# A change to a kernel

A Trainium2 kernel in Tile for eight cores. Each change is traced through the code before it is run; then its result is given, and at the end why.

## The inputs

From the reference program:

~~~python
kernel_name = 'mk_perceiver_d1_seqx_r4_b5b664'
~~~

The reference program's inputs, by name, type and shape, before any split over the cores:

~~~text
x: bfloat16 [64, 64, 256]
ctx_768: bfloat16 [64, 256, 192]
L0_xattn_Wq: bfloat16 [256, 512]
L0_xattn_Wk: bfloat16 [192, 512]
L0_xattn_Wv: bfloat16 [192, 512]
L0_xattn_Wo: bfloat16 [512, 256]
L0_xattn_bo: bfloat16 [256]
L0_attn_Wq: bfloat16 [256, 256]
L0_attn_bq: bfloat16 [256]
L0_attn_Wk: bfloat16 [256, 256]
L0_attn_bk: bfloat16 [256]
L0_attn_Wv: bfloat16 [256, 256]
L0_attn_bv: bfloat16 [256]
L0_attn_Wo: bfloat16 [256, 256]
L0_attn_bo: bfloat16 [256]
L0_attn_rw: bfloat16 [16, 16, 64]
L0_ffn_router_w: bfloat16 [256, 8]
L0_ffn_w_in: bfloat16 [8, 256, 256]
L0_ffn_b_in: bfloat16 [8, 256]
L0_ffn_w_out: bfloat16 [8, 256, 256]
L0_ffn_b_out: bfloat16 [8, 256]
~~~

## The kernel

This version passes the check below. Parts that the changes do not touch are left out, as marked.

~~~python
import concourse.bass as bass
import concourse.tile as tile
from concourse import libnrt, mybir
F32 = mybir.dt.float32
BF16 = mybir.dt.bfloat16
ALU = mybir.AluOpType
ACTF = mybir.ActivationFunctionType
AX = mybir.AxisListType
ET = mybir.EngineType
_CORES = ("core_a", "core_b", "hbm")
NT = 4
BIG = -3.0e38
def input_shard_spec():
    return {"x": (_CORES, None, None), "ctx_768": (_CORES, None, None)}
ARRIVAL = {("ctx", 0): 2650, "wk": 4200, ("x", 0): 4100, "wv": 5200, "wq": 6000, ("ctx", 1): 6600, ("x", 1): 7000,
           ("ctx", 2): 8200, ("ctx", 3): 8200, "bo": 8400, "wo": 9200, "bo2": 9400, "rw": 9600, "lb": 9800, "lWk": 10200,
           "lWq": 10600, "lWv": 11000, "bv": 11200, "lWo": 11600, "rt": 11800, "bout": 12000, ("win", 0): 13600, "bin": 14400,
           ("wout", 0): 16000, ("win", 1): 17600, ("wout", 1): 19200}
CH = {"q": (0, 8000), "c": (0, 3000, 12000, 15000), "a": (0, 3000, 12000, 15000), "l": (0, 12000), "r": (0, 12000), "e": (0, 12000)}
class Bank:
    def __init__(self, dt=F32, tag="m"):
        self.dt, self.tag, self.t = dt, tag, None
class Step:
    def __init__(self, opts, r, w, alloc, free, chain):
        self.opts, self.r, self.w, self.alloc, self.free, self.chain = opts, r, w, alloc, free, chain
        self.deps, self.users, self.end, self.rank = set(), [], None, 0.0
class Plan:
    BANKS = {"m": 7, "y": 1}
    LAT = 110.0
    def __init__(self):
        self.steps, self.writers, self.at = [], {}, {}
    def add(self, opts, r=(), w=(), alloc=(), free=(), chain=0.0):
        s = Step(opts, r, w, alloc, free, chain)
        for k in r:
            s.deps.update(self.writers.get(k, ()))
        for k in w:
            self.writers.setdefault(k, []).append(s)
        for d in s.deps:
            d.users.append(s)
        self.steps.append(s)
        return s
    def order(self):
        for s in reversed(self.steps):
            dur = min(o[0] for o in s.opts.values())
            s.rank = dur + max((u.rank + self.LAT for u in s.users), default=0.0)
        free_at = {}
        banks = {k: [0.0] * n for k, n in self.BANKS.items()}
        left, done, out = list(self.steps), set(), []
        while left:
            best = None
            for s in left:
# ... lines 52 to 62 left out
                for eng, (dur, fn) in s.opts.items():
                    start = max(ready, free_at.get(eng, 0.0))
                    key = (start, s.chain - s.rank) if len(s.opts) == 1 else (start, s.chain - s.rank + 1e-3 * dur)
                    if best is None or key < best[0]:
                        best = (key, s, eng, dur, fn, start)
            key, s, eng, dur, fn, start = best
            s.end = start + dur
            free_at[eng] = s.end
            for b in s.alloc:
                av = banks[b.tag]
# ... lines 73 to 79 left out
def kernel(tc, ins, outs):
    nc = tc.nc
    out = outs[0]
    V, S, G, P, D = nc.vector, nc.scalar, nc.gpsimd, nc.tensor, nc.sync
# ... lines 84 to 88 left out
    ):
        def bcast(nm):
            bc[nm] = cst.tile([128, 256], BF16, name="bc_" + nm)
            D.dma_start(out=bc[nm][:], in_=ins[nm][:].unsqueeze(0).to_broadcast([128, 256]))
        def load_lw(nm):
            lw[nm] = cst.tile([128, 2, 256], BF16, name="l" + nm)
            D.dma_start(out=lw[nm][:], in_=ins["L0_attn_" + nm][:, :].rearrange("(k p) e -> p k e", p=128))
        bc, lw = {}, {}
        ctx = cst.tile([128, 8, 2, 192], BF16, name="ctx")
        ctxv = ins["ctx_768"][:, :, :].rearrange("b (p u) c -> p b u c", u=2)
        x_sb = cst.tile([128, NT, 256], BF16, name="x_sb")
        xv = ins["x"][:, :, :].rearrange("(t b) i d -> (b i) t d", t=NT)
        wk_sb = cst.tile([128, 2, 512], BF16, name="wk_sb")
        wv_sb = cst.tile([128, 2, 512], BF16, name="wv_sb")
        wq_sb = cst.tile([128, 2, 512], BF16, name="wq_sb")
# ... lines 104 to 114 left out
        wo_sb = cst.tile([128, 4, 256], BF16, name="wo_sb")
        D.dma_start(out=wo_sb[:], in_=ins["L0_xattn_Wo"][:, :].rearrange("(k p) e -> p k e", p=128))
        bcast("L0_attn_bo")
        rw_sb = cst.tile([128, 2, 64], BF16, name="rw_sb")
        D.dma_start(out=rw_sb[:], in_=ins["L0_attn_rw"][:, :, :].rearrange("(m h) d f -> (h d) m f", m=2))
        lb = cst.tile([128, 2, 2], BF16, name="lb")
        for i, nm in enumerate(("bq", "bk")):
# ... lines 122 to 127 left out
        rt_sb = cst.tile([128, 2, 8], BF16, name="rt_sb")
        D.dma_start(out=rt_sb[:], in_=ins["L0_ffn_router_w"][:, :].rearrange("(k p) e -> p k e", p=128))
        bout = cst.tile([8, 256], BF16, name="bout")
        D.dma_start(out=bout[:], in_=ins["L0_ffn_b_out"][:, :])
        win = cst.tile([128, 8, 2, 256], BF16, name="win")
        wout = cst.tile([128, 8, 2, 256], BF16, name="wout")
        bin_b = cst.tile([128, 8, 2], BF16, name="bin_b")
# ... lines 135 to 139 left out
        ident = cst.tile([128, 128], BF16, name="ident")
        mhalf = cst.tile([128, NT], F32, name="mhalf")
        v_sb = cst.tile([128, 16, 8, 65], BF16, name="v_sb")
        vext = [cst.tile([128, 16, 17], BF16, name=f"vext{t}") for t in range(NT)]
        kvbd = [cst.tile([128, 2, 8, 34], BF16, name=f"kvbd{t}") for t in range(NT)]
        m8 = [(cst.tile([128, 8], F32, name=f"m8_{t}"), cst.tile([128, 14], F32, name=f"lgx{t}")) for t in range(NT)]
        sel = cst.tile([8, 8, 128], BF16, name="sel")
        par = cst.tile([128, 2], F32, name="par")
        rwbd = cst.tile([128, 2, 128], BF16, name="rwbd")
        lbf = cst.tile([128, 2, 2], F32, name="lbf")
        binf = cst.tile([128, 8, 2], F32, name="binf")
        ctxT = cst.tile([128, NT, 2, 512], BF16, name="ctxT")
        kT = cst.tile([128, NT, 4, 512], BF16, name="kT")
        xnT = kp_.tile([128, 2, 512], BF16, name="xnT")
        qT = kp_.tile([128, 4, 512], BF16, name="qT")
        xb = kp_.tile([128, NT, 256], F32, name="xb")
        x1 = kp_.tile([128, NT, 256], F32, name="x1")
        x1b = kp_.tile([128, NT, 256], F32, name="x1b")
        xn2T = kp_.tile([128, 2, 512], BF16, name="xn2T")
        rden = kp_.tile([128, NT, 8], F32, name="rden")
        x2 = kp_.tile([128, NT, 256], F32, name="x2")
        xn3T = kp_.tile([128, 2, 512], BF16, name="xn3T")
        gT = kp_.tile([8, 512], BF16, name="gT")
        osb = [kp_.tile([128, 256], BF16, name=f"osb{t}") for t in range(NT)]
        plan = Plan()
        dma = plan.at
        box = {}
        def tile_of(key, shape, dt=BF16, pool=None, tag=None, bufs=None):
            if key not in box:
                nm = "_".join(str(k) for k in key) if isinstance(key, tuple) else key
                box[key] = (pool or kp_).tile(shape, dt, name=nm, **({"tag": tag, "bufs": bufs} if tag else {}))
            return box[key]
        def claim(b):
            if b.t is None:
                b.t = ps.tile([128, 512 if b.dt is F32 else 1024], b.dt, tag=b.tag, name="bank_" + b.tag, bufs=Plan.BANKS[b.tag])
            return b.t
        def pe(dur, fn, r, w, alloc=(), free=(), chain=0.0):
            plan.add({"PE": (dur, fn)}, r, w, alloc, free, chain)
        def act(cols, fn, r, w, free=(), chain=0.0):
            plan.add({"ACT": (55 + 0.835 * cols, fn)}, r, w, (), free, chain)
        def dve(dur, fn, r, w, free=(), chain=0.0):
            plan.add({"DVE": (dur, fn)}, r, w, (), free, chain)
        def pool(dur, fn, r, w, chain=0.0):
            plan.add({"POOL": (dur, fn)}, r, w, (), (), chain)
        def evac(cols, dst, src, r, w, free=(), chain=0.0, fast=False):
            plan.add({"ACT": (55 + 0.835 * cols, lambda: S.copy(dst(), src())),
                      "DVE": ((cols / (2 if fast else 1) + 62) / 0.96, lambda: V.tensor_copy(dst(), src()))}, r, w, (), free, chain)
        SM = 80.0
        def constants():
# ... lines 189 to 191 left out
            G.affine_select(out=ident[:], in_=ident[:], compare_op=ALU.not_equal, fill=1.0, base=0,
                            pattern=[[-1, 128]], channel_multiplier=1)
            b = Bank()
            for _ in range(8):
                P.matmul(claim(b)[:], warm[:, 0:128], warm[:], start=True, stop=True)
            V.memset(mhalf[:], -0.5)
            V.memset(v_sb[:, :, :, 64:65], 1.0)
            for t in range(NT):
                V.memset(vext[t][:, :, 16:17], 1.0)
                V.memset(m8[t][0][:, 2:8], BIG)
                V.memset(m8[t][1][:, 8:14], BIG)
            for t in range(NT):
                V.memset(kvbd[t][:], 0.0)
            V.memset(sel[:], 0.0)
        def late_constants():
            def seldiag():
                G.affine_select(out=sel[:], in_=sel[:], compare_op=ALU.not_equal, fill=1.0, base=0,
                                pattern=[[-1, 8], [0, 128]], channel_multiplier=1)
            def block_rw():
                idv = ident[:].rearrange("p (a two d) -> p two a d", two=2, d=16)
                for hh in range(2):
                    V.tensor_reduce(out=par[:, hh : hh + 1], in_=idv[:, hh], axis=AX.XY, op=ALU.add)
                    V.tensor_scalar(out=rwbd[:, :, hh * 64 : hh * 64 + 64], in0=rw_sb[:], scalar1=par[:, hh : hh + 1],
                                    scalar2=None, op0=ALU.mult)
            pool(1033, seldiag, (), ["sel"])
            pool(130, lambda: G.tensor_copy(lbf[:], lb[:]), ["lb"], ["lbf"])
            pool(140, lambda: G.tensor_copy(binf[:], bin_b[:]), ["bin"], ["binf"])
            dve(560, block_rw, ["rw"], ["rwbd"])
        def layernorm(src, n, keys_in, keys_out, ch, nm):
            mv = lambda: tile_of((nm, "mv"), [128, n, 2], F32)
            rs = lambda: tile_of((nm, "rs"), [128, n], F32)
            def stats(i):
                st = tile_of((nm, "st", i), [128, 6], F32)
                V.bn_stats(out=st[:], in_=src(i))
                V.bn_aggr(out=mv()[:, i, :], in_=st[:])
            def apply(i):
                V.tensor_scalar(out=tile_of((nm, i), [128, 256])[:], in0=src(i), scalar1=mv()[:, i, 0:1],
                                scalar2=rs()[:, i : i + 1], op0=ALU.subtract, op1=ALU.mult)
            for i in range(n):
                dve(480, lambda i=i: stats(i), [keys_in[i]], [(nm, "mv")], chain=ch)
            dve(SM, lambda: V.tensor_scalar(out=rs()[:], in0=mv()[:, :, 1], scalar1=1e-5, scalar2=None, op0=ALU.add),
                [(nm, "mv")], [(nm, "var")], chain=ch)
            pool(340 + 165 * n, lambda: G.tensor_tensor(out=rs()[:], in0=rs()[:], in1=mhalf[:, 0:n], op=ALU.pow),
                 [(nm, "var")], [(nm, "rs")], chain=ch)
            for i in range(n):
                dve(256, lambda i=i: apply(i), [(nm, "rs")], [keys_out[i]], chain=ch)
        def turn(dst, src, key_in, key_out, ch):
            b = Bank(BF16)
            def go():
                for k in range(2):
                    P.transpose(claim(b)[:, k * 128 : k * 128 + 128], src()[:, k * 128 : k * 128 + 128], ident[:])
            pe(132, go, [key_in], [b], [b], chain=ch)
            evac(256, dst, lambda: b.t[:, 0:256].rearrange("p (k c) -> p k c", k=2), [b], [key_out], [b], ch, fast=True)
        def context(t, ch):
            b = Bank(BF16)
            def turns():
                for ab in range(2):
                    for u in range(4):
                        P.transpose(claim(b)[:, ab * 512 + u * 128 : ab * 512 + u * 128 + 128],
                                    ctx[:, 2 * t + u // 2, u % 2, ab * 64 : ab * 64 + 128], ident[:])
# ... lines 252 to 255 left out
            A, B = lambda: ctxT[:, t, 0, :], lambda: ctxT[:, t, 1, :]
            def keys(g, be, bo):
                pe_, po_ = claim(be), claim(bo)
                ce, co = slice(256 * g, 256 * g + 128), slice(256 * g + 128, 256 * g + 256)
                P.matmul(pe_[:], wk_sb[:, 0, ce], A(), start=True, stop=False)
                P.matmul(po_[:], wk_sb[:, 1, co], B(), start=True, stop=False)
                P.matmul(pe_[:], wk_sb[64:128, 1, ce], B()[64:128], start=False, stop=True)
                P.matmul(po_[:], wk_sb[0:64, 0, co], A()[0:64], start=False, stop=True)
            def values(g, be, bo):
                pe_, po_ = claim(be), claim(bo)
                je, jo = slice(256 * g, 256 * g + 128), slice(256 * g + 128, 256 * g + 256)
                P.matmul(pe_[:], A()[:, je], wv_sb[:, 0, :], start=True, stop=False)
                P.matmul(po_[:], B()[:, jo], wv_sb[:, 1, :], start=True, stop=False)
                P.matmul(pe_[:], B()[64:128, je], wv_sb[64:128, 1, :], start=False, stop=True)
                P.matmul(po_[:], A()[0:64, jo], wv_sb[0:64, 0, :], start=False, stop=True)
            for g in range(2):
                bk = [Bank(), Bank()]
                pe(800, lambda g=g, bk=bk: keys(g, *bk), [("ctxT", t), "wk"], bk, bk, chain=ch)
                for i in range(2):
                    evac(512, lambda g=g, i=i: kT[:, t, 2 * g + i, :], lambda i=i, bk=bk: bk[i].t[:], [bk[i]], [("kT", t)], [bk[i]], ch)
            for g in range(2):
                bv = [Bank(), Bank()]
                pe(800, lambda g=g, bv=bv: values(g, *bv), [("ctxT", t), "wv"], bv, bv, chain=ch)
                for i in range(2):
                    evac(512, lambda g=g, i=i: v_sb[:, 4 * t + 2 * g + i, :, 0:64],
                         lambda i=i, bv=bv: bv[i].t[:].rearrange("p (h d) -> p h d", h=8), [bv[i]], [("v", t)], [bv[i]], ch)
        def queries(hf, ch):
            hs = slice(256 * hf, 256 * hf + 256)
            layernorm(lambda i: x_sb[:, 2 * hf + i, :], 2, [("x", hf)] * 2, [("xn", 2 * hf + i) for i in range(2)], ch, f"ln1_{hf}")
            for i in range(2):
                c = hf * 256 + i * 128
                turn(lambda c=c: xnT[:, :, c : c + 128], lambda i=i: box[f"ln1_{hf}", i], ("xn", 2 * hf + i), ("xnT", hf), ch)
            def project(g, b):
                for pr in range(2):
                    for k in range(2):
                        e0 = (2 * g + pr) * 128
                        P.matmul(claim(b)[:, pr * 256 : pr * 256 + 256], wq_sb[:, k, e0 : e0 + 128], xnT[:, k, hs], start=(k == 0), stop=(k == 1))
            for g in range(2):
                b = Bank()
                pe(524, lambda g=g, b=b: project(g, b), [("xnT", hf), "wq"], [b], [b], chain=ch)
                evac(512, lambda g=g: qT[:, 2 * g : 2 * g + 2, hs], lambda b=b: b.t[:].rearrange("p (r c) -> p r c", r=2), [b], [("qT", hf)], [b], ch)
            for i in range(2):
                t = 2 * hf + i
                pool(623, lambda t=t: G.tensor_tensor(out=xb[:, t, :], in0=x_sb[:, t, :], in1=bc["L0_xattn_bo"][:], op=ALU.add),
                     [("x", hf), "bo"], [("xb", t)], ch)
        def xattn(t, ch):
            P_ = lambda bb: tile_of(("p", t, bb), [128, 2, 2, 4, 64])
            def scores(bb, sp):
                tok = slice(t * 128 + bb * 64, t * 128 + bb * 64 + 64)
                for u in range(2):
                    j0 = bb * 256 + u * 128
                    for pr in range(4):
                        for hh in range(2):
                            r = slice(hh * 64, hh * 64 + 64)
                            c0 = (u * 4 + pr) * 64
                            P.matmul(claim(sp[hh])[:, c0 : c0 + 64], kT[r, t, pr, j0 : j0 + 128], qT[r, pr, tok],
                                     start=True, stop=True, skip_group_check=True)
            for bb in range(2):
                sp = [Bank(), Bank()]
                pe(300, lambda bb=bb, sp=sp: scores(bb, sp), [("kT", t), ("qT", t // 2)], sp, sp, chain=ch)
                for hh in range(2):
                    act(512, lambda bb=bb, hh=hh, sp=sp: S.activation(P_(bb)[:, hh].rearrange("p u r i -> p (u r i)"), sp[hh].t[:], ACTF.Exp, scale=0.125),
                        [sp[hh]], [("p", t)], [sp[hh]], ch)
            o_sb = lambda: tile_of(("o", t), [128, 8, 64])
            def weighted(g, b):
                ov = claim(b)[:, 0:260].rearrange("p (h e) -> p h e", h=4)
                for h4 in range(4):
                    h = 4 * g + h4
                    for u in range(2):
                        for bb in range(2):
                            P.matmul(ov[bb * 64 : bb * 64 + 64, h4, :], P_(bb)[:, h % 2, u, h // 2, :],
                                     v_sb[:, 4 * t + 2 * bb + u, h, :], start=(u == 0), stop=(u == 1), skip_group_check=True)
            def normalise(g, b):
                ov = b.t[:, 0:260].rearrange("p (h e) -> p h e", h=4)
                rd = rden[:, t, 4 * g : 4 * g + 4]
                V.reciprocal(rd, ov[:, :, 64])
                V.tensor_tensor(out=o_sb()[:, 4 * g : 4 * g + 4, :], in0=ov[:, :, 0:64],
                                in1=rd.unsqueeze(2).to_broadcast([128, 4, 64]), op=ALU.mult)
            for g in range(2):
                b = Bank()
                pe(430, lambda g=g, b=b: weighted(g, b), [("p", t), ("v", t)], [b], [b], chain=ch)
                dve(480, lambda g=g, b=b: normalise(g, b), [b], [("o", t)], [b], ch)
            bt, by = Bank(BF16), Bank()
            oT = lambda: tile_of(("oT", t), [128, 4, 128])
            def turns():
                for k in range(4):
                    P.transpose(claim(bt)[:, k * 128 : k * 128 + 128], o_sb()[:, 2 * k : 2 * k + 2, :].rearrange("p h d -> p (h d)"), ident[:])
            def project():
                for k in range(4):
                    P.matmul(claim(by)[:, 0:256], oT()[:, k, :], wo_sb[:, k, :], start=(k == 0), stop=(k == 3))
# ... lines 346 to 352 left out
        def linear(hf, ch):
            hs = slice(hf * 256, hf * 256 + 256)
            kp = lambda: tile_of(("kp", hf), [128, 4, 2, 2, 128])
            qp = lambda: tile_of(("qp", hf), [128, 4, 2, 256])
            A_ = lambda nm: tile_of((nm, hf), [128, 2, 256])
            def project(nm, b):
                for m in range(2):
                    for k in range(2):
                        P.matmul(claim(b)[:, m * 256 : m * 256 + 256], lw[nm][:, k, m * 128 : m * 128 + 128], xn2T[:, k, hs],
                                 start=(k == 0), stop=(k == 1))
            for i, nm in ((1, "Wk"), (0, "Wq")):
                b = Bank()
                pe(524, lambda nm=nm, b=b: project(nm, b), [("xn2T", hf), "l" + nm], [b], [b], chain=ch)
                for m in range(2):
                    plan.add({"ACT": (270, lambda nm=nm, b=b, m=m, i=i: S.activation(A_(nm)[:, m, :], b.t[:, m * 256 : m * 256 + 256], ACTF.Identity, bias=lbf[:, i, m : m + 1])),
                              "DVE": (335, lambda nm=nm, b=b, m=m, i=i: V.tensor_scalar(out=A_(nm)[:, m, :], in0=b.t[:, m * 256 : m * 256 + 256], scalar1=lbf[:, i, m : m + 1], scalar2=None, op0=ALU.add))},
                             [b, "lbf"], [(nm, hf)], (), [b] if m else (), ch)
            def relu(dst, b):
                V.tensor_scalar(out=dst, in0=b.t[:], scalar1=0.0, scalar2=1e-6, op0=ALU.max, op1=ALU.add)
            def kfeat(kb):
                for tt in range(2):
                    for m in range(2):
                        for r in range(4):
                            rs = slice(32 * r, 32 * r + 32)
                            c0 = (tt * 2 + m) * 128
                            P.matmul(claim(kb[r])[:, c0 : c0 + 128], A_("Wk")[rs, m, tt * 128 : tt * 128 + 128], rwbd[rs, m, :],
                                     start=True, stop=True, tile_position=(32 * r, 0))
            def qfeat(qb):
                for m in range(2):
                    for r in range(4):
                        rs = slice(32 * r, 32 * r + 32)
                        P.matmul(claim(qb[r])[:, m * 256 : m * 256 + 256], rwbd[rs, m, :], A_("Wq")[rs, m, :],
                                 start=True, stop=True, tile_position=(32 * r, 0))
            kb = [Bank() for _ in range(4)]
            pe(480, lambda: kfeat(kb), [("Wk", hf), "rwbd"], kb, kb, chain=ch)
            for r in range(4):
                dve(598, lambda r=r: relu(kp()[:, r].rearrange("p t m f -> p (t m f)"), kb[r]), [kb[r]], [("kp", hf)], [kb[r]], ch)
            def values(t, b):
                for k in range(2):
                    P.matmul(claim(b)[:, 0:256], xn2T[:, k, t * 128 : t * 128 + 128], lw["Wv"][:, k, :], start=(k == 0), stop=(k == 1))
# ... lines 393 to 400 left out
            pe(400, lambda: qfeat(qb), [("Wq", hf), "rwbd"], qb, qb, chain=ch)
            for r in range(4):
                dve(598, lambda r=r: relu(qp()[:, r].rearrange("p m f -> p (m f)"), qb[r]), [qb[r]], [("qp", hf)], [qb[r]], ch)
            def kvsum(t, bk):
                for pr in range(8):
                    for bb in range(2):
                        r = slice(bb * 64, bb * 64 + 64)
                        P.matmul(claim(bk[bb])[:, pr * 34 : pr * 34 + 34], kp()[r, pr % 4, t % 2, pr // 4, :],
                                 vext[t][r, 2 * pr : 2 * pr + 2, :].rearrange("p h d -> p (h d)"), start=True, stop=True)
            def reads(t, bn):
                for pr in range(8):
                    for bb in range(2):
                        c = (t % 2) * 128 + bb * 64
                        P.matmul(claim(bn)[bb * 64 : bb * 64 + 64, pr * 34 : pr * 34 + 34], qp()[:, pr % 4, pr // 4, c : c + 64],
                                 kvbd[t][:, bb, pr, :], start=True, stop=True)
            def normalise(t, bn):
                nv = bn.t[:, 0:272].rearrange("p (h e) -> p h e", h=16)
                rn = tile_of(("rn", t), [128, 16], F32)
                V.tensor_scalar(out=rn[:], in0=nv[:, :, 16], scalar1=1e-6, scalar2=None, op0=ALU.add)
                V.reciprocal(rn[:], rn[:])
                V.tensor_tensor(out=tile_of(("o2", t), [128, 16, 16])[:], in0=nv[:, :, 0:16],
                                in1=rn[:].unsqueeze(2).to_broadcast([128, 16, 16]), op=ALU.mult)
            def project2(t, by):
                for k in range(2):
                    P.matmul(claim(by)[:, 0:256], box["o2T", t][:, k, :], lw["Wo"][:, k, :], start=(k == 0), stop=(k == 1))
            for tt in range(2):
                t = 2 * hf + tt
                bk, bn, by = [Bank(), Bank()], Bank(), Bank()
                pe(260, lambda t=t, bk=bk: kvsum(t, bk), [("kp", hf), ("vext", t)], bk, bk, chain=ch)
# ... lines 430 to 435 left out
                pe(430, lambda t=t, bn=bn: reads(t, bn), [("qp", hf), ("kvbd", t)], [bn], [bn], chain=ch)
# ... lines 437 to 442 left out
        def router(hf, ch):
            T = lambda nm, shape, dt=F32: tile_of((nm, hf), [128, 2] + shape, dt)
            b, bt = Bank(), Bank(BF16)
            def logits(tt):
                tsl = slice((2 * hf + tt) * 128, (2 * hf + tt) * 128 + 128)
                for k in range(2):
                    P.matmul(claim(b)[:, tt * 8 : tt * 8 + 8], xn3T[:, k, tsl], rt_sb[:, k, :], start=(k == 0), stop=(k == 1))
            def best(tt):
                top, lgx = m8[2 * hf + tt]
                mx, z, rep = T("mx", [8]), T("z", [8]), T("rep", [14])
                V.tensor_copy(lgx[:, 0:8], b.t[:, tt * 8 : tt * 8 + 8])
                V.max(out=mx[:, tt, :], in_=lgx[:, 0:8])
                V.tensor_scalar(out=z[:, tt, :], in0=lgx[:, 0:8], scalar1=mx[:, tt, 0:1], scalar2=None, op0=ALU.subtract)
                V.tensor_copy(top[:, 0:2], mx[:, tt, 0:2])
                V.match_replace(out=rep[:, tt, :], in_to_replace=top[:], in_values=lgx[:], imm_value=BIG)
            def gates():
                th, z, pr, sm, rep = T("th", [8]), T("z", [8]), T("pr", [8]), T("sm", []), T("rep", [14])
                V.tensor_scalar(out=z[:], in0=th[:], scalar1=-1.0, scalar2=1.0, op0=ALU.mult, op1=ALU.add)
                V.reciprocal(z[:], z[:])
                V.scalar_tensor_tensor(out=pr[:], in0=th[:], scalar=1.0, in1=z[:], op0=ALU.add, op1=ALU.mult)
                V.tensor_reduce(out=sm[:], in_=pr[:], axis=AX.X, op=ALU.add)
                V.reciprocal(sm[:], sm[:])
                V.scalar_tensor_tensor(out=pr[:], in0=rep[:, :, 0:8], scalar=BIG, in1=pr[:], op0=ALU.is_equal, op1=ALU.mult)
                V.tensor_tensor(out=T("gb", [8], BF16)[:], in0=pr[:], in1=sm[:].unsqueeze(2).to_broadcast([128, 2, 8]), op=ALU.mult)
            def turns():
                for tt in range(2):
                    P.transpose(claim(bt)[0:8, tt * 128 : tt * 128 + 128], T("gb", [8], BF16)[:, tt, :], ident[:])
            for tt in range(2):
                pe(70, lambda tt=tt: logits(tt), [("xn3T", 2 * hf + tt), "rt"], [(b, tt)], [b] if tt == 0 else (), chain=ch)
                dve(500, lambda tt=tt: best(tt), [(b, tt)], [("z", hf)], [b] if tt else (), ch)
            act(16, lambda: S.activation(T("th", [8])[:], T("z", [8])[:], ACTF.Tanh, scale=0.5), [("z", hf)], [("th", hf)], chain=ch)
            dve(900, gates, [("th", hf)], [("gb", hf)], chain=ch)
            pe(132, turns, [("gb", hf)], [bt], [bt], chain=ch)
            dve(200, lambda: V.tensor_copy(gT[:, hf * 256 : hf * 256 + 256], bt.t[0:8, 0:256]), [bt], [("gT", hf)], [bt], ch)
        def experts(hf, ch):
            hs = slice(hf * 256, hf * 256 + 256)
            by = Bank(tag="y")
            H = lambda e: tile_of(("h", hf, e), [128, 2, 256], pool=wk, tag="h", bufs=4)
            HG = lambda e: tile_of(("hg", hf, e), [128, 2, 256], pool=wk, tag="hg", bufs=4)
            def bias():
                for tt in range(2):
                    P.matmul(claim(by)[:, tt * 256 : tt * 256 + 256], gT[:, hf * 256 + tt * 128 : hf * 256 + tt * 128 + 128], bout[:],
                             start=(tt == 0), stop=False, skip_group_check=True)
            def hidden(e, b):
                for m in range(2):
                    for k in range(2):
                        P.matmul(claim(b)[:, m * 256 : m * 256 + 256], win[:, e, k, m * 128 : m * 128 + 128], xn3T[:, k, hs], start=(k == 0), stop=(k == 1))
            def spread(e, b):
                P.matmul(claim(b)[:, 0:256], sel[:, e, :], gT[:, hs], start=True, stop=True)
            def gate(e, b):
                V.tensor_tensor(out=HG(e)[:], in0=H(e)[:], in1=b.t[:, 0:256].unsqueeze(1).to_broadcast([128, 2, 256]), op=ALU.mult)
            def project(e, tt):
                for k in range(2):
                    P.matmul(claim(by)[:, tt * 256 : tt * 256 + 256], HG(e)[:, k, tt * 128 : tt * 128 + 128], wout[:, e, k, :],
                             start=False, stop=(e == 7 and k == 1), skip_group_check=True)
            for e in range(8):
                b, bg = Bank(), Bank()
                n = 8 * hf + e
                pe(524, lambda e=e, b=b: hidden(e, b), [("xn3T", 2 * hf), ("xn3T", 2 * hf + 1), ("win", e // 4)], [b], [b], chain=ch)
                for m in range(2):
                    act(256, lambda e=e, b=b, m=m: S.activation(H(e)[:, m, :], b.t[:, m * 256 : m * 256 + 256], ACTF.Gelu_apprx_tanh, bias=binf[:, e, m : m + 1]),
                        [b, "binf", ("hg", n - 4), "exps"], [("h", n)], [b] if m else (), ch)
                pe(131, lambda e=e, bg=bg: spread(e, bg), [("gT", hf), "sel"], [bg], [bg], chain=ch)
                dve(598, lambda e=e, bg=bg: gate(e, bg), [bg, ("h", n), ("y", n - 4)], [("hg", n)], [bg], ch)
                if e == 0:
                    pe(262, bias, [("gT", hf), "bout"], [("y0", hf)], [by], chain=ch)
                for tt in range(2):
                    pe(262, lambda e=e, tt=tt: project(e, tt), [("hg", n), ("y0", hf), ("wout", e // 4)], [("y", n), ("ye", hf, tt)], chain=ch)
            for tt in range(2):
                t = 2 * hf + tt
                dve(335, lambda t=t, tt=tt: V.tensor_tensor(out=osb[t][:], in0=x2[:, t, :], in1=by.t[:, tt * 256 : tt * 256 + 256], op=ALU.add),
                    [("ye", hf, tt), ("x2", t)], [("osb", t)], [by] if tt else (), ch)
        for key, at in ARRIVAL.items():
            dma[key] = at
        late_constants()
        for hf in range(2):
# ... lines 519 to 523 left out
        for hf in range(2):
# ... lines 525 to 527 left out
        for hf in range(2):
# ... lines 529 to 533 left out
        gath = kp_.tile([128, NT, 7, 256], BF16, name="gath")
# ... lines 535 to 556 left out
~~~

## The check

Each version is built for the chip and then run in the instruction-level simulator with its race detector on. The run must end, and the outputs must be finite and agree with the reference within bounds. A version can fail by a data race, a semaphore race, a deadlock, NaN or inf, wrong values, a read of memory that it has not written, or a refusal by the build. The simulator fills memory that was never written with NaN and refuses most reads of bytes that still belong to an earlier tile. Tile gives a tile its slot at its first write; tiles of one tag take their slots in the order in which the code first writes them, while other ready work may be reordered; a deadlock over slots is found when the kernel is built.

## Change 1, to the kernel above

~~~diff
--- before.py
+++ after.py
@@ -21,16 +21,18 @@
     def __init__(self, dt=F32, tag="m"):
         self.dt, self.tag, self.t = dt, tag, None
 class Step:
-    def __init__(self, opts, r, w, alloc, free, chain):
-        self.opts, self.r, self.w, self.alloc, self.free, self.chain = opts, r, w, alloc, free, chain
+    def __init__(self, opts, r, w, alloc, free, chain, mode):
+        self.opts, self.r, self.w, self.alloc, self.free, self.chain, self.mode = opts, r, w, alloc, free, chain, mode
         self.deps, self.users, self.end, self.rank = set(), [], None, 0.0
 class Plan:
     BANKS = {"m": 7, "y": 1}
-    LAT = 110.0
+    LAT = 130.0
+    SWITCH = 109.0
+    SHARED = 350.0
     def __init__(self):
         self.steps, self.writers, self.at = [], {}, {}
-    def add(self, opts, r=(), w=(), alloc=(), free=(), chain=0.0):
-        s = Step(opts, r, w, alloc, free, chain)
+    def add(self, opts, r=(), w=(), alloc=(), free=(), chain=0.0, mode=None):
+        s = Step(opts, r, w, alloc, free, chain, mode)
         for k in r:
             s.deps.update(self.writers.get(k, ()))
         for k in w:
@@ -43,7 +45,7 @@
         for s in reversed(self.steps):
             dur = min(o[0] for o in s.opts.values())
             s.rank = dur + max((u.rank + self.LAT for u in s.users), default=0.0)
-        free_at = {}
+        free_at, mode = {}, "full"
         banks = {k: [0.0] * n for k, n in self.BANKS.items()}
         left, done, out = list(self.steps), set(), []
         while left:
@@ -61,13 +63,17 @@
                 if ready is None:
                     continue
                 for eng, (dur, fn) in s.opts.items():
-                    start = max(ready, free_at.get(eng, 0.0))
-                    key = (start, s.chain - s.rank) if len(s.opts) == 1 else (start, s.chain - s.rank + 1e-3 * dur)
+                    start = max(ready + (self.SHARED if eng == "DVE" and len(s.opts) > 1 else 0.0), free_at.get(eng, 0.0))
+                    if eng == "PE" and s.mode != mode:
+                        start += self.SWITCH
+                    key = (start, s.chain - s.rank)
                     if best is None or key < best[0]:
                         best = (key, s, eng, dur, fn, start)
             key, s, eng, dur, fn, start = best
             s.end = start + dur
             free_at[eng] = s.end
+            if eng == "PE":
+                mode = s.mode
             for b in s.alloc:
                 av = banks[b.tag]
                 av.remove(min(av))
@@ -138,11 +144,12 @@
                 D.dma_start(out=bin_b[:], in_=ins["L0_ffn_b_in"][:, :].rearrange("e (m p) -> p e m", p=128), allow_slow_non_contiguous=True)
             D.dma_start(out=wout[:, 4 * i : 4 * i + 4], in_=ins["L0_ffn_w_out"][4 * i : 4 * i + 4, :, :].rearrange("e (k p) h -> p e k h", p=128))
         ident = cst.tile([128, 128], BF16, name="ident")
-        mhalf = cst.tile([128, NT], F32, name="mhalf")
         v_sb = cst.tile([128, 16, 8, 65], BF16, name="v_sb")
         vext = [cst.tile([128, 16, 17], BF16, name=f"vext{t}") for t in range(NT)]
         kvbd = [cst.tile([128, 2, 8, 34], BF16, name=f"kvbd{t}") for t in range(NT)]
-        m8 = [(cst.tile([128, 8], F32, name=f"m8_{t}"), cst.tile([128, 14], F32, name=f"lgx{t}")) for t in range(NT)]
+        tops = [cst.tile([128, 2, 8], F32, name=f"top{i}") for i in range(2)]
+        lgxs = [cst.tile([128, 2, 14], F32, name=f"lgx{i}") for i in range(2)]
+        epsb = cst.tile([128, 128], BF16, name="epsb")
         sel = cst.tile([8, 8, 128], BF16, name="sel")
         par = cst.tile([128, 2], F32, name="par")
         rwbd = cst.tile([128, 2, 128], BF16, name="rwbd")
@@ -173,8 +180,8 @@
             if b.t is None:
                 b.t = ps.tile([128, 512 if b.dt is F32 else 1024], b.dt, tag=b.tag, name="bank_" + b.tag, bufs=Plan.BANKS[b.tag])
             return b.t
-        def pe(dur, fn, r, w, alloc=(), free=(), chain=0.0):
-            plan.add({"PE": (dur, fn)}, r, w, alloc, free, chain)
+        def pe(dur, fn, r, w, alloc=(), free=(), chain=0.0, mode="full"):
+            plan.add({"PE": (dur, fn)}, r, w, alloc, free, chain, mode)
         def act(cols, fn, r, w, free=(), chain=0.0):
             plan.add({"ACT": (55 + 0.835 * cols, fn)}, r, w, (), free, chain)
         def dve(dur, fn, r, w, free=(), chain=0.0):
@@ -192,17 +199,18 @@
             G.affine_select(out=ident[:], in_=ident[:], compare_op=ALU.not_equal, fill=1.0, base=0,
                             pattern=[[-1, 128]], channel_multiplier=1)
             b = Bank()
-            for _ in range(8):
+            for _ in range(4):
                 P.matmul(claim(b)[:], warm[:, 0:128], warm[:], start=True, stop=True)
-            V.memset(mhalf[:], -0.5)
             V.memset(v_sb[:, :, :, 64:65], 1.0)
             for t in range(NT):
                 V.memset(vext[t][:, :, 16:17], 1.0)
-                V.memset(m8[t][0][:, 2:8], BIG)
-                V.memset(m8[t][1][:, 8:14], BIG)
             for t in range(NT):
                 V.memset(kvbd[t][:], 0.0)
+            for hf in range(2):
+                V.memset(tops[hf][:, :, 2:8], BIG)
+                V.memset(lgxs[hf][:, :, 8:14], BIG)
             V.memset(sel[:], 0.0)
+            V.memset(epsb[:], 1e-6)
         def late_constants():
             def seldiag():
                 G.affine_select(out=sel[:], in_=sel[:], compare_op=ALU.not_equal, fill=1.0, base=0,
@@ -219,22 +227,25 @@
             dve(560, block_rw, ["rw"], ["rwbd"])
         def layernorm(src, n, keys_in, keys_out, ch, nm):
             mv = lambda: tile_of((nm, "mv"), [128, n, 2], F32)
-            rs = lambda: tile_of((nm, "rs"), [128, n], F32)
+            rs = lambda: tile_of((nm, "rs"), [128, 2, n], F32)
             def stats(i):
                 st = tile_of((nm, "st", i), [128, 6], F32)
                 V.bn_stats(out=st[:], in_=src(i))
                 V.bn_aggr(out=mv()[:, i, :], in_=st[:])
+            def scale():
+                rv = rs()
+                G.tensor_scalar(out=rv[:, 0, :], in0=mv()[:, :, 1], scalar1=1e-5, scalar2=-0.5, op0=ALU.add, op1=ALU.pow)
+                G.scalar_tensor_tensor(out=rv[:, 1, :], in0=mv()[:, :, 0], scalar=-1.0, in1=rv[:, 0, :], op0=ALU.mult, op1=ALU.mult)
             def apply(i):
-                V.tensor_scalar(out=tile_of((nm, i), [128, 256])[:], in0=src(i), scalar1=mv()[:, i, 0:1],
-                                scalar2=rs()[:, i : i + 1], op0=ALU.subtract, op1=ALU.mult)
+                V.tensor_scalar(out=tile_of((nm, i), [128, 256])[:], in0=src(i), scalar1=rs()[:, 0, i : i + 1],
+                                scalar2=rs()[:, 1, i : i + 1], op0=ALU.mult, op1=ALU.add)
+            def apply_act(i):
+                S.activation(tile_of((nm, i), [128, 256])[:], src(i), ACTF.Identity, bias=rs()[:, 1, i : i + 1], scale=rs()[:, 0, i : i + 1])
             for i in range(n):
                 dve(480, lambda i=i: stats(i), [keys_in[i]], [(nm, "mv")], chain=ch)
-            dve(SM, lambda: V.tensor_scalar(out=rs()[:], in0=mv()[:, :, 1], scalar1=1e-5, scalar2=None, op0=ALU.add),
-                [(nm, "mv")], [(nm, "var")], chain=ch)
-            pool(340 + 165 * n, lambda: G.tensor_tensor(out=rs()[:], in0=rs()[:], in1=mhalf[:, 0:n], op=ALU.pow),
-                 [(nm, "var")], [(nm, "rs")], chain=ch)
+            pool(450 + 165 * n, scale, [(nm, "mv")], [(nm, "rs")], chain=ch)
             for i in range(n):
-                dve(256, lambda i=i: apply(i), [(nm, "rs")], [keys_out[i]], chain=ch)
+                plan.add({"ACT": (270, lambda i=i: apply_act(i)), "DVE": (256, lambda i=i: apply(i))}, [(nm, "rs")], [keys_out[i]], (), (), ch)
         def turn(dst, src, key_in, key_out, ch):
             b = Bank(BF16)
             def go():
@@ -254,31 +265,35 @@
                 evac(512, lambda ab=ab: ctxT[:, t, ab, :], lambda ab=ab: b.t[:, ab * 512 : ab * 512 + 512], [b], [("ctxT", t)],
                      [b] if ab else (), ch, fast=True)
             A, B = lambda: ctxT[:, t, 0, :], lambda: ctxT[:, t, 1, :]
-            def keys(g, be, bo):
-                pe_, po_ = claim(be), claim(bo)
+            def keys(g, be, bo, low):
                 ce, co = slice(256 * g, 256 * g + 128), slice(256 * g + 128, 256 * g + 256)
-                P.matmul(pe_[:], wk_sb[:, 0, ce], A(), start=True, stop=False)
-                P.matmul(po_[:], wk_sb[:, 1, co], B(), start=True, stop=False)
-                P.matmul(pe_[:], wk_sb[64:128, 1, ce], B()[64:128], start=False, stop=True)
-                P.matmul(po_[:], wk_sb[0:64, 0, co], A()[0:64], start=False, stop=True)
-            def values(g, be, bo):
-                pe_, po_ = claim(be), claim(bo)
+                if low:
+                    P.matmul(be.t[:], wk_sb[64:128, 1, ce], B()[64:128], start=False, stop=True)
+                    P.matmul(bo.t[:], wk_sb[0:64, 0, co], A()[0:64], start=False, stop=True)
+                else:
+                    P.matmul(claim(be)[:], wk_sb[:, 0, ce], A(), start=True, stop=False)
+                    P.matmul(claim(bo)[:], wk_sb[:, 1, co], B(), start=True, stop=False)
+            def values(g, be, bo, low):
                 je, jo = slice(256 * g, 256 * g + 128), slice(256 * g + 128, 256 * g + 256)
-                P.matmul(pe_[:], A()[:, je], wv_sb[:, 0, :], start=True, stop=False)
-                P.matmul(po_[:], B()[:, jo], wv_sb[:, 1, :], start=True, stop=False)
-                P.matmul(pe_[:], B()[64:128, je], wv_sb[64:128, 1, :], start=False, stop=True)
-                P.matmul(po_[:], A()[0:64, jo], wv_sb[0:64, 0, :], start=False, stop=True)
-            for g in range(2):
-                bk = [Bank(), Bank()]
-                pe(800, lambda g=g, bk=bk: keys(g, *bk), [("ctxT", t), "wk"], bk, bk, chain=ch)
-                for i in range(2):
-                    evac(512, lambda g=g, i=i: kT[:, t, 2 * g + i, :], lambda i=i, bk=bk: bk[i].t[:], [bk[i]], [("kT", t)], [bk[i]], ch)
-            for g in range(2):
-                bv = [Bank(), Bank()]
-                pe(800, lambda g=g, bv=bv: values(g, *bv), [("ctxT", t), "wv"], bv, bv, chain=ch)
-                for i in range(2):
-                    evac(512, lambda g=g, i=i: v_sb[:, 4 * t + 2 * g + i, :, 0:64],
-                         lambda i=i, bv=bv: bv[i].t[:].rearrange("p (h d) -> p h d", h=8), [bv[i]], [("v", t)], [bv[i]], ch)
+                if low:
+                    P.matmul(be.t[:], B()[64:128, je], wv_sb[64:128, 1, :], start=False, stop=True)
+                    P.matmul(bo.t[:], A()[0:64, jo], wv_sb[0:64, 0, :], start=False, stop=True)
+                else:
+                    P.matmul(claim(be)[:], A()[:, je], wv_sb[:, 0, :], start=True, stop=False)
+                    P.matmul(claim(bo)[:], B()[:, jo], wv_sb[:, 1, :], start=True, stop=False)
+            for fn, wkey in ((keys, "wk"), (values, "wv")):
+                bks = [[Bank(), Bank()] for _ in range(2)]
+                for g in range(2):
+                    pe(526, lambda g=g, bks=bks, fn=fn: fn(g, *bks[g], False), [("ctxT", t), wkey], [(bks[g][0], "hi")], bks[g], chain=ch)
+                for g in range(2):
+                    pe(263, lambda g=g, bks=bks, fn=fn: fn(g, *bks[g], True), [(bks[g][0], "hi")], bks[g], chain=ch, mode="rows2")
+                    for i in range(2):
+                        b = bks[g][i]
+                        if fn is keys:
+                            evac(512, lambda g=g, i=i: kT[:, t, 2 * g + i, :], lambda b=b: b.t[:], [b], [("kT", t)], [b], ch)
+                        else:
+                            evac(512, lambda g=g, i=i: v_sb[:, 4 * t + 2 * g + i, :, 0:64],
+                                 lambda b=b: b.t[:].rearrange("p (h d) -> p h d", h=8), [b], [("v", t)], [b], ch)
         def queries(hf, ch):
             hs = slice(256 * hf, 256 * hf + 256)
             layernorm(lambda i: x_sb[:, 2 * hf + i, :], 2, [("x", hf)] * 2, [("xn", 2 * hf + i) for i in range(2)], ch, f"ln1_{hf}")
@@ -312,7 +327,7 @@
                                      start=True, stop=True, skip_group_check=True)
             for bb in range(2):
                 sp = [Bank(), Bank()]
-                pe(300, lambda bb=bb, sp=sp: scores(bb, sp), [("kT", t), ("qT", t // 2)], sp, sp, chain=ch)
+                pe(264, lambda bb=bb, sp=sp: scores(bb, sp), [("kT", t), ("qT", t // 2)], sp, sp, chain=ch, mode="rows2")
                 for hh in range(2):
                     act(512, lambda bb=bb, hh=hh, sp=sp: S.activation(P_(bb)[:, hh].rearrange("p u r i -> p (u r i)"), sp[hh].t[:], ACTF.Exp, scale=0.125),
                         [sp[hh]], [("p", t)], [sp[hh]], ch)
@@ -333,7 +348,7 @@
                                 in1=rd.unsqueeze(2).to_broadcast([128, 4, 64]), op=ALU.mult)
             for g in range(2):
                 b = Bank()
-                pe(430, lambda g=g, b=b: weighted(g, b), [("p", t), ("v", t)], [b], [b], chain=ch)
+                pe(264, lambda g=g, b=b: weighted(g, b), [("p", t), ("v", t)], [b], [b], chain=ch, mode="cols2")
                 dve(480, lambda g=g, b=b: normalise(g, b), [b], [("o", t)], [b], ch)
             bt, by = Bank(BF16), Bank()
             oT = lambda: tile_of(("oT", t), [128, 4, 128])
@@ -367,8 +382,10 @@
                     plan.add({"ACT": (270, lambda nm=nm, b=b, m=m, i=i: S.activation(A_(nm)[:, m, :], b.t[:, m * 256 : m * 256 + 256], ACTF.Identity, bias=lbf[:, i, m : m + 1])),
                               "DVE": (335, lambda nm=nm, b=b, m=m, i=i: V.tensor_scalar(out=A_(nm)[:, m, :], in0=b.t[:, m * 256 : m * 256 + 256], scalar1=lbf[:, i, m : m + 1], scalar2=None, op0=ALU.add))},
                              [b, "lbf"], [(nm, hf)], (), [b] if m else (), ch)
-            def relu(dst, b):
-                V.tensor_scalar(out=dst, in0=b.t[:], scalar1=0.0, scalar2=1e-6, op0=ALU.max, op1=ALU.add)
+            def relu(dst, b, w):
+                plan.add({"ACT": (482, lambda: S.activation(dst(), b.t[:], ACTF.Relu)),
+                          "DVE": (598, lambda: V.tensor_scalar(out=dst(), in0=b.t[:], scalar1=0.0, scalar2=None, op0=ALU.max))},
+                         [b], [w], (), [b], ch)
             def kfeat(kb):
                 for tt in range(2):
                     for m in range(2):
@@ -384,9 +401,9 @@
                         P.matmul(claim(qb[r])[:, m * 256 : m * 256 + 256], rwbd[rs, m, :], A_("Wq")[rs, m, :],
                                  start=True, stop=True, tile_position=(32 * r, 0))
             kb = [Bank() for _ in range(4)]
-            pe(480, lambda: kfeat(kb), [("Wk", hf), "rwbd"], kb, kb, chain=ch)
+            pe(480, lambda: kfeat(kb), [("Wk", hf), "rwbd"], kb, kb, chain=ch, mode="rows4")
             for r in range(4):
-                dve(598, lambda r=r: relu(kp()[:, r].rearrange("p t m f -> p (t m f)"), kb[r]), [kb[r]], [("kp", hf)], [kb[r]], ch)
+                relu(lambda r=r: kp()[:, r].rearrange("p t m f -> p (t m f)"), kb[r], ("kp", hf))
             def values(t, b):
                 for k in range(2):
                     P.matmul(claim(b)[:, 0:256], xn2T[:, k, t * 128 : t * 128 + 128], lw["Wv"][:, k, :], start=(k == 0), stop=(k == 1))
@@ -398,21 +415,29 @@
                                                          in1=bc["L0_attn_bv"][:].rearrange("p (h d) -> p h d", h=16), op=ALU.add),
                     [b, "bv"], [("vext", t)], [b], ch)
             qb = [Bank() for _ in range(4)]
-            pe(400, lambda: qfeat(qb), [("Wq", hf), "rwbd"], qb, qb, chain=ch)
+            pe(400, lambda: qfeat(qb), [("Wq", hf), "rwbd"], qb, qb, chain=ch, mode="rows4")
             for r in range(4):
-                dve(598, lambda r=r: relu(qp()[:, r].rearrange("p m f -> p (m f)"), qb[r]), [qb[r]], [("qp", hf)], [qb[r]], ch)
+                relu(lambda r=r: qp()[:, r].rearrange("p m f -> p (m f)"), qb[r], ("qp", hf))
             def kvsum(t, bk):
+                for bb in range(2):
+                    r = slice(bb * 64, bb * 64 + 64)
+                    P.matmul(claim(bk[bb])[:, 0:272], epsb[r, :], vext[t][r, :, :].rearrange("p h d -> p (h d)"),
+                             start=True, stop=False, skip_group_check=True)
                 for pr in range(8):
                     for bb in range(2):
                         r = slice(bb * 64, bb * 64 + 64)
                         P.matmul(claim(bk[bb])[:, pr * 34 : pr * 34 + 34], kp()[r, pr % 4, t % 2, pr // 4, :],
-                                 vext[t][r, 2 * pr : 2 * pr + 2, :].rearrange("p h d -> p (h d)"), start=True, stop=True)
+                                 vext[t][r, 2 * pr : 2 * pr + 2, :].rearrange("p h d -> p (h d)"),
+                                 start=False, stop=(pr == 7), skip_group_check=True)
             def reads(t, bn):
+                for bb in range(2):
+                    P.matmul(claim(bn)[bb * 64 : bb * 64 + 64, 0:272], epsb[:, 0:64], kvbd[t][:, bb].rearrange("p r e -> p (r e)"),
+                             start=True, stop=False, skip_group_check=True)
                 for pr in range(8):
                     for bb in range(2):
                         c = (t % 2) * 128 + bb * 64
                         P.matmul(claim(bn)[bb * 64 : bb * 64 + 64, pr * 34 : pr * 34 + 34], qp()[:, pr % 4, pr // 4, c : c + 64],
-                                 kvbd[t][:, bb, pr, :], start=True, stop=True)
+                                 kvbd[t][:, bb, pr, :], start=False, stop=(pr == 7), skip_group_check=True)
             def normalise(t, bn):
                 nv = bn.t[:, 0:272].rearrange("p (h e) -> p h e", h=16)
                 rn = tile_of(("rn", t), [128, 16], F32)
@@ -426,14 +451,14 @@
             for tt in range(2):
                 t = 2 * hf + tt
                 bk, bn, by = [Bank(), Bank()], Bank(), Bank()
-                pe(260, lambda t=t, bk=bk: kvsum(t, bk), [("kp", hf), ("vext", t)], bk, bk, chain=ch)
+                pe(420, lambda t=t, bk=bk: kvsum(t, bk), [("kp", hf), ("vext", t)], bk, bk, chain=ch, mode="rows2")
                 for bb in range(2):
                     for hh in range(2):
                         rs, cs = slice(64 * hh, 64 * hh + 64), slice(17 * hh, 17 * hh + 17)
                         evac(136, lambda t=t, bb=bb, rs=rs, cs=cs: kvbd[t][rs, bb, :, cs],
                              lambda bk=bk, bb=bb, rs=rs, cs=cs: bk[bb].t[:, 0:272].rearrange("p (r e) -> p r e", r=8)[rs, :, cs],
                              [bk[bb]], [("kvbd", t)], [bk[bb]] if hh else (), ch)
-                pe(430, lambda t=t, bn=bn: reads(t, bn), [("qp", hf), ("kvbd", t)], [bn], [bn], chain=ch)
+                pe(420, lambda t=t, bn=bn: reads(t, bn), [("qp", hf), ("kvbd", t)], [bn], [bn], chain=ch, mode="cols2")
                 dve(640, lambda t=t, bn=bn: normalise(t, bn), [bn], [("o2", t)], [bn], ch)
                 turn(lambda t=t: tile_of(("o2T", t), [128, 2, 128])[:], lambda t=t: box["o2", t][:].rearrange("p h d -> p (h d)"), ("o2", t), ("o2T", t), ch)
                 pe(262, lambda t=t, by=by: project2(t, by), [("o2T", t), "lWo"], [by], [by], chain=ch)
@@ -447,14 +472,16 @@
                 tsl = slice((2 * hf + tt) * 128, (2 * hf + tt) * 128 + 128)
                 for k in range(2):
                     P.matmul(claim(b)[:, tt * 8 : tt * 8 + 8], xn3T[:, k, tsl], rt_sb[:, k, :], start=(k == 0), stop=(k == 1))
-            def best(tt):
-                top, lgx = m8[2 * hf + tt]
-                mx, z, rep = T("mx", [8]), T("z", [8]), T("rep", [14])
-                V.tensor_copy(lgx[:, 0:8], b.t[:, tt * 8 : tt * 8 + 8])
-                V.max(out=mx[:, tt, :], in_=lgx[:, 0:8])
-                V.tensor_scalar(out=z[:, tt, :], in0=lgx[:, 0:8], scalar1=mx[:, tt, 0:1], scalar2=None, op0=ALU.subtract)
-                V.tensor_copy(top[:, 0:2], mx[:, tt, 0:2])
-                V.match_replace(out=rep[:, tt, :], in_to_replace=top[:], in_values=lgx[:], imm_value=BIG)
+            lgx, top = lgxs[hf], tops[hf]
+            def best():
+                mx = T("mx", [8])
+                for tt in range(2):
+                    V.max(out=mx[:, tt, :], in_=lgx[:, tt, 0:8])
+                V.tensor_tensor(out=T("z", [8])[:], in0=lgx[:, :, 0:8], in1=mx[:, :, 0:1].to_broadcast([128, 2, 8]), op=ALU.subtract)
+            def mark():
+                V.tensor_copy(top[:, :, 0:2], T("mx", [8])[:, :, 0:2])
+                for tt in range(2):
+                    V.match_replace(out=T("rep", [14])[:, tt, :], in_to_replace=top[:, tt, :], in_values=lgx[:, tt, :], imm_value=BIG)
             def gates():
                 th, z, pr, sm, rep = T("th", [8]), T("z", [8]), T("pr", [8]), T("sm", []), T("rep", [14])
                 V.tensor_scalar(out=z[:], in0=th[:], scalar1=-1.0, scalar2=1.0, op0=ALU.mult, op1=ALU.add)
@@ -468,10 +495,12 @@
                 for tt in range(2):
                     P.transpose(claim(bt)[0:8, tt * 128 : tt * 128 + 128], T("gb", [8], BF16)[:, tt, :], ident[:])
             for tt in range(2):
-                pe(70, lambda tt=tt: logits(tt), [("xn3T", 2 * hf + tt), "rt"], [(b, tt)], [b] if tt == 0 else (), chain=ch)
-                dve(500, lambda tt=tt: best(tt), [(b, tt)], [("z", hf)], [b] if tt else (), ch)
+                pe(70, lambda tt=tt: logits(tt), [("xn3T", 2 * hf + tt), "rt"], [b], [b] if tt == 0 else (), chain=ch)
+            evac(16, lambda: lgx[:, :, 0:8], lambda: b.t[:, 0:16].rearrange("p (t e) -> p t e", t=2), [b], [("lg", hf)], [b], ch)
+            dve(300, best, [("lg", hf)], [("z", hf)], (), ch)
             act(16, lambda: S.activation(T("th", [8])[:], T("z", [8])[:], ACTF.Tanh, scale=0.5), [("z", hf)], [("th", hf)], chain=ch)
-            dve(900, gates, [("th", hf)], [("gb", hf)], chain=ch)
+            dve(300, mark, [("z", hf)], [("rep", hf)], (), ch)
+            dve(800, gates, [("th", hf), ("rep", hf)], [("gb", hf)], chain=ch)
             pe(132, turns, [("gb", hf)], [bt], [bt], chain=ch)
             dve(200, lambda: V.tensor_copy(gT[:, hf * 256 : hf * 256 + 256], bt.t[0:8, 0:256]), [bt], [("gT", hf)], [bt], ch)
         def experts(hf, ch):
~~~

### Trace

1. Hunks in order.
- `Step`/`Plan`: adds a `mode` field, `LAT` 130, `SWITCH` for PE mode changes, `SHARED` for DVE in shared steps. It touches only the issue order.
- Tiles: `mhalf` and `m8` go; `tops` [128,2,8], `lgxs` [128,2,14] and `epsb` [128,128] come. `constants` memsets them; warm-up runs 4 times.
- `layernorm`: `rs` becomes [128,2,n], GpSimd computes scale and shift, and apply runs on ACT or DVE.
- `context`: keys and values split into a full-row half and a half-row half, two banks per group.
- `xattn`: durations and modes only.
- `linear`: relu drops the 1e-6 and may run on ACT; `kvsum` and `reads` add an `epsb` matmul and accumulate.
- `router`: one evacuation, then `best`, `mark`, `gates`.

2. Planner fields. `add` has `mode=None` and `pe` passes "full" by default; `s.mode != mode` is tested only for `eng == "PE"`. The key is a two-element tuple and ties keep the first candidate. Bank test lines in `order` are left out and unchanged. `s.end` still follows `start + dur`. Nothing here supplies synchronisation: Tile derives that from the emitted instructions.

3. Does the context split lose a dependency? First trip, keys, g=0: `pe(526, ...)` writes `(bks[0][0], "hi")` and allocates two banks. The low step reads that key and writes both banks. Evacuations are added after it, read `b`, and free it. Thus hi → low → evac. `be.t` is read without `claim`, but hi has claimed it by then. Middle trip, keys g=1, uses banks 2 and 3; last trip, values g=1, uses its own pair. `fn=fn`, `g=g`, `bks=bks` and `b=b` bind each lambda, and `fn is keys` is evaluated while the loop runs. Data order closes.

4. Does hi g=1 between hi g=0 and low g=0 clear partial sums? The Trainium skill's PSUM page says `first_mm` clears one 2 KiB bank over the written quadrants. Each [128,512] fp32 output is one bank, and g=1 has different banks; low has `start=False`. The sum survives. The two low matmuls of a group use rows 64..127 and 0..63 but write separate banks, so the row-tile rule for one bank is not met.

5. Can holding banks longer deadlock? Three hi steps can hold 6 of 7 banks. Each low step allocates nothing, and each evacuation allocates nothing, so every held pair can drain without another slot. No circle arises here.
   Router: `b` is allocated by the tt=0 step; tt=1 shares it. If tt=1 were ordered first, its claim would be uncounted until tt=0. Both have equal durations and equal users, and the earlier-listed one wins ties, but readiness could differ. That leaves a small chance.
   Experts: `hidden` may hold banks until a gelu waiting for `("hg", n - 4)`, while `spread` needs a bank. The changed timings could shift this, yet n=4..7 hold only four, and later ones need the second half's `xn3T`. Small remaining chance.

6. Layernorm values. `rv[:,0,:] = (var + 1e-5)^-0.5`, then `rv[:,1,:] = mean * -1 * rv0`. Apply gives x·rv0 + rv1, equal to the old (x − mean)·rstd. Shapes are [128,n] on all operands. Is GpSimd legal? All operands are SBUF fp32, so the PSUM prohibition is not met. The skill does not say whether `scalar_tensor_tensor` is accepted on GpSimd; this stays open as a build risk. The second op reads partitions its own core wrote, and Tile tracks the dependency anyway. ACT receives [128,1] fp32 pointer scale and bias, a form the ScalarE page permits.

7. Who writes before reading? `rs` is written whole by `scale`; `("rs")` gates both applies. `mv` has n aggregations, all writers of `(nm,"mv")`. `tile_of((nm,i))` is fully written by either engine. `epsb` is memset whole in `constants`; the call site is left out. `mhalf` and `m8` have no printed remaining reader. Growth is under 1 KiB per partition.

8. Relu without eps. `dst` and `b` are parameters, so the two lambdas are bound per call; `r=r` binds the caller's slice. Four steps write four r slices of `kp`, all under `("kp", hf)`. The bf16 output is in SBUF; the fp32 source is one bank.

9. `kvsum`. For bb=0, `epsb[0:64, :]` times `vext[t][0:64]` writes 128 partitions, columns 0..271, `start=True`. bb=1 uses another bank. Then pr=0 adds columns 0..33, pr=3 adds 102..135, pr=7 adds 238..271: exactly 272. The bits of all those columns were set, so each adds. The result is Σ(relu + 1e-6)·v. One row tile per bank throughout.

10. `reads`. Does bb=1's `start=True` erase bb=0? bb=0 writes partitions 0..63, bb=1 writes 64..127. The PSUM page clears bank × written quadrants, so quadrants 2 and 3 do not touch 0 and 1. Next, pr=0..7 accumulate with `start=False`. `epsb[:, 0:64]` with K=128 adds 1e-6 times the column sum of `kvbd`, which is what eps in qp contributed. `("kvbd", t)` gates the step. Column tiles may share a bank at different partitions. Both match the old mathematics.

11. Router. Each logits step writes `b`, so the evacuation waits for both. tt=1's `start=True` clears bits, not tt=0's finished data. Evacuation fills `lgx[:, :, 0:8]`; columns 8..13 hold BIG from `constants`. `best` writes `mx` and `z`; `mark` fills `top[:, :, 0:2]` while 2..7 hold BIG. Six BIG entries match six BIG cells, and the top two logits become BIG in `rep`. `gates` waits for `th` and `rep`; its overwrite of `z` follows the Tanh that reads it. `lgx[:, :, 0:8]` minus `mx[:, :, 0:1]` broadcast equals the old scalar subtraction. The values agree.

12. ACT functions. Identity, Relu and copy are cheap functions; the ScalarE page places such fillers in every set, and the load pass covers the rest.

13. Weighing. No certain fault was found. The riskiest new access is the accumulation in `reads` over two half-bank starts; `claim(bn)[bb * 64 : bb * 64 + 64, 0:272]` keeps them in separate quadrants and closes it. What remains is possible only: refusal of a GpSimd operation, or an allocation order among banks that the left-out `order` lines govern. The forecast is a pass.

Verdict before the run: it passes the check (chance of passing: 79 in 100).

### Result

The version was refused by the build.

~~~text
AssertionError: transpose output must match lhsT dtype out.dtype=float32 lhsT.dtype=bfloat16
~~~

## Trying a fix

The message names a transpose whose output is float32 while its lhsT is bfloat16. In `context`, `b = Bank(BF16)` is meant for `turns`, which calls `claim(b)` only when the plan's steps run. The change adds `b = bks[g][i]` to the same function. Planning ends with `b` naming the last values bank, a default F32 `Bank()`. The deferred `turns` therefore claims that bank and transposes bf16 `ctx` into it. The `ctxT` evacuation also reads `b` late. The default `b=b` protects only the new evacuations. A separate loop name leaves the outer `b` unrebound, and so cures both late readers. The other printed uses of `b` are parameters, bound defaults, or assigned once in their function.

~~~diff
--- before.py
+++ after.py
@@ -289,10 +289,10 @@
                     pe(263, lambda g=g, bks=bks, fn=fn: fn(g, *bks[g], True), [(bks[g][0], "hi")], bks[g], chain=ch, mode="rows2")
                     for i in range(2):
-                        b = bks[g][i]
+                        bo = bks[g][i]
                         if fn is keys:
-                            evac(512, lambda g=g, i=i: kT[:, t, 2 * g + i, :], lambda b=b: b.t[:], [b], [("kT", t)], [b], ch)
+                            evac(512, lambda g=g, i=i: kT[:, t, 2 * g + i, :], lambda bo=bo: bo.t[:], [bo], [("kT", t)], [bo], ch)
                         else:
                             evac(512, lambda g=g, i=i: v_sb[:, 4 * t + 2 * g + i, :, 0:64],
-                                 lambda b=b: b.t[:].rearrange("p (h d) -> p h d", h=8), [b], [("v", t)], [b], ch)
+                                 lambda bo=bo: bo.t[:].rearrange("p (h d) -> p h d", h=8), [bo], [("v", t)], [bo], ch)
         def queries(hf, ch):
             hs = slice(256 * hf, 256 * hf + 256)
~~~

With `bo` as the loop name, `turns` and its two evacuations keep the BF16 bank, and each keys or values evacuation still binds its own F32 bank. The `bo` parameters of `keys` and `values` are local and unaffected. No tile, byte or step is added. The build stopped early, so a later refusal, such as of `G.scalar_tensor_tensor`, or a fault in the new accumulation or bank order may still show. These risks are smaller than the clear cure. Chance of passing: 80 in 100.

The patched version was refused by the build.

~~~text
AssertionError: tensor_scalar on nc.gpsimd: op0=add and op1=pow must each be one of bypass, add, subtract, mult, max, min, is_equal, is_gt, is_ge, is_le, is_lt, the Pool engine's TENSOR_SCALAR op set (neuron-cc: NCC_IXCG966 "Instruction engine check failed (Pool)"; a bit-vector op pair is a Vector-engine-only form there, NCC_IBIR766). not_equal and the bit-vector ops run on nc.vector.tensor_scalar; divide, pow, mod and abs_max on neither engine's tensor_scalar
~~~

### A second try, on top of the first

The run shows the first fault gone: the float32 transpose refusal has been replaced by one that it hid. In `layernorm`, the new `scale` issues `G.tensor_scalar` with `op0=ALU.add, op1=ALU.pow`; the message allows that Pool instruction add and mult but not pow, and rules pow out of the Vector form too. The kernel before the change took the power with `G.tensor_tensor` against `mhalf`, whose tile and memset the change removed. A repair can bring that tensor of -0.5 back, with an add by 1e-5 and a tensor-tensor power into `rv[:, 0, :]`. The fused negated mean is better split as well, into a permitted mult and a tensor-tensor product, since acceptance of `G.scalar_tensor_tensor` is unshown.

~~~diff
--- before.py
+++ after.py
@@ -145,4 +145,5 @@
             D.dma_start(out=wout[:, 4 * i : 4 * i + 4], in_=ins["L0_ffn_w_out"][4 * i : 4 * i + 4, :, :].rearrange("e (k p) h -> p e k h", p=128))
         ident = cst.tile([128, 128], BF16, name="ident")
+        mhalf = cst.tile([128, NT], F32, name="mhalf")
         v_sb = cst.tile([128, 16, 8, 65], BF16, name="v_sb")
         vext = [cst.tile([128, 16, 17], BF16, name=f"vext{t}") for t in range(NT)]
@@ -202,4 +203,5 @@
             for _ in range(4):
                 P.matmul(claim(b)[:], warm[:, 0:128], warm[:], start=True, stop=True)
+            V.memset(mhalf[:], -0.5)
             V.memset(v_sb[:, :, :, 64:65], 1.0)
             for t in range(NT):
@@ -235,6 +237,8 @@
             def scale():
                 rv = rs()
-                G.tensor_scalar(out=rv[:, 0, :], in0=mv()[:, :, 1], scalar1=1e-5, scalar2=-0.5, op0=ALU.add, op1=ALU.pow)
-                G.scalar_tensor_tensor(out=rv[:, 1, :], in0=mv()[:, :, 0], scalar=-1.0, in1=rv[:, 0, :], op0=ALU.mult, op1=ALU.mult)
+                G.tensor_scalar(out=rv[:, 0, :], in0=mv()[:, :, 1], scalar1=1e-5, scalar2=None, op0=ALU.add)
+                G.tensor_tensor(out=rv[:, 0, :], in0=rv[:, 0, :], in1=mhalf[:, 0:n], op=ALU.pow)
+                G.tensor_scalar(out=rv[:, 1, :], in0=mv()[:, :, 0], scalar1=-1.0, scalar2=None, op0=ALU.mult)
+                G.tensor_tensor(out=rv[:, 1, :], in0=rv[:, 1, :], in1=rv[:, 0, :], op=ALU.mult)
             def apply(i):
                 V.tensor_scalar(out=tile_of((nm, i), [128, 256])[:], in0=src(i), scalar1=rs()[:, 0, i : i + 1],
~~~

The four operations give the reciprocal deviation, then minus mean times it, so both apply forms keep their values, and the scale and shift stay on GpSimd. Only add and mult remain in its `tensor_scalar`; the power uses the form that passed before the change. `mhalf` costs 16 data bytes per partition and is written in `constants`. Later build rules, accumulation checks or bank order could still fail, though their printed arithmetic closes. Chance of passing: 80 in 100.

The patched version passed the check.

The run bears out the whole patch, which cures both refusals; nothing was run on a chip. It gives up part of the change's fusion: two GpSimd instructions in `scale` become four, with `mhalf` and its memset back. The `bo` rename is confirmed by the changed message. No run tested the replacement of `G.scalar_tensor_tensor` alone, so that hunk is not proven necessary. The printed lines show no other place to mend.

## Why change 1 failed

The first refusal is decided by Python's late-bound closures, seen in the code, with the dtype match that the message states. The planner's key was evaluated eagerly, so it still held the BF16 bank and the ordering looked right. Before the change the loops of `context` used `bk` and `bv`, which left `b` alone.

The second refusal is decided by a rule that its message states: an operation allowed in one instruction form is not thereby allowed in another. The earlier kernel was protected because it added 1e-5 with `V.tensor_scalar` and took the power as a GpSimd `tensor_tensor`, a form that the build accepts.

On a chip. The build refuses this version, so no program exists and nothing reaches a chip.

The trace in hindsight. Step 3 went wrong. It wrote "`b=b` bind each lambda" and "Data order closes". It checked that the new lambdas captured the new `b`, and assumed without checking that nothing else in `context` used that name. The unchanged evacuation line has `lambda ab=ab: b.t[...]`, which captures `ab` but not `b`. Listing every use of `b` in the function, and then evaluating `turns()` after the last trip (values, g=1, i=1), gives an F32 bank before any run.

Step 6 tested GpSimd legality by where the operands lie and by their dtype. Its open doubt was about `scalar_tensor_tensor`, while the second refusal fell on the `tensor_scalar` one line above, whose `op1=ALU.pow` it never questioned. The move of the power from `tensor_tensor` to `tensor_scalar` was visible in the diff and deserved its own doubt. The runs leave the step's own doubt unsettled, since the patched version no longer issues that instruction.

Step 13's "No certain fault was found" falls with step 3: that fault is certain on every schedule. Step 1's "It touches only the issue order" is also too narrow, though it has no part in either refusal: `order` picks `eng` and `fn` by the same key, so `SHARED` can also move a shared step between ACT and DVE.

To carry over. When a change to a kernel that defers its instructions in closures assigns a name inside a function, check every nested function or lambda there that reads the name from that function without binding it by a default argument or a parameter, using the value that the name holds when the closure runs. When a change moves an operation into another instruction form, check that the engine accepts the operation in that form.
